# A change to a kernel

A Trainium2 kernel in raw Bass. Each change is traced through the code before it is run; then its result is given, and at the end why.

## The inputs

The reference program's inputs, by name, type and shape:

~~~text
L0_attn_x: float32 [2, 1024, 128]
L0_attn_Wq: float32 [128, 128]
L0_attn_Wk: float32 [128, 128]
L0_attn_Wv: float32 [128, 128]
L0_attn_Wf: float32 [128, 128]
L0_attn_bf: float32 [128]
L0_attn_Wg: float32 [128, 128]
L0_attn_Wout: float32 [128, 128]
L0_attn_gamma: float32 [128]
L0_attn_beta: float32 [128]
L0_ffn_W1: float32 [512, 128]
L0_ffn_b1: float32 [512]
L0_ffn_W2: float32 [128, 512]
L0_ffn_b2: float32 [128]
L1_attn_W_attn: float32 [128, 256]
L1_attn_b_attn: float32 [256]
L1_attn_W_k2: float32 [128, 128]
L1_attn_b_k2: float32 [128]
L1_attn_W_proj: float32 [128, 128]
L1_attn_b_proj: float32 [128]
L1_ffn_Wr: float32 [8, 128]
L1_ffn_br: float32 [8]
L1_ffn_W1: float32 [8, 512, 128]
L1_ffn_b1: float32 [8, 512]
L1_ffn_W2: float32 [8, 128, 512]
L1_ffn_b2: float32 [8, 128]
L2_attn_ln_gamma: float32 [128]
L2_attn_ln_beta: float32 [128]
L2_attn_Wq: float32 [128, 1024]
L2_attn_Wk: float32 [128, 1024]
L2_attn_Wv: float32 [128, 1024]
L2_attn_Wo: float32 [1024, 128]
L2_ffn_w_up: float32 [512, 128]
L2_ffn_w_down: float32 [128, 512]
L3_attn_lmlg: float32 [128]
L3_attn_theta: float32 [128]
L3_attn_last_conv_init: float32 [128]
L3_ffn_norm_g: float32 [128]
L3_ffn_norm_b: float32 [128]
L3_ffn_slot_g: float32 [128]
L3_ffn_slot_b: float32 [128]
L3_ffn_scale: float32 [1]
L3_ffn_slot_embeds: float32 [16, 64, 128]
L3_ffn_Wg: float32 [16, 128, 256]
L3_ffn_bg: float32 [16, 256]
L3_ffn_Wu: float32 [16, 128, 256]
L3_ffn_bu: float32 [16, 256]
L3_ffn_Wd: float32 [16, 256, 128]
L3_ffn_bd: float32 [16, 128]
~~~

## The kernel

This version passes the check below. Parts that the changes do not touch are left out, as marked.

~~~python
from contextlib import ExitStack
import numpy as np
import concourse.bass as bass
from concourse import mybir
F32 = mybir.dt.float32
F32R = mybir.dt.float32r
BF16 = mybir.dt.bfloat16
ALU = mybir.AluOpType
ACT = mybir.ActivationFunctionType
AX = mybir.AxisListType.X
P = 128
D = 128
BATCH, SEQ = 2, 1024
TOK = BATCH * SEQ
NT = TOK // P
TPB = SEQ // P
CH = 512
NCH = TOK // CH
TPC = CH // P
DFF = 4 * D
MFF = DFF // P
# ... lines 22 to 24 left out
ds = bass.ds
class Stage:
# ... lines 27 to 35 left out
    def sb(self, name, shape, dt=F32):
        return self.stack.enter_context(self.nc.sbuf_tensor(f"{self.name}_{name}", shape, dt))
    def ps(self, name, shape, dt=F32):
        return self.stack.enter_context(self.nc.psum_tensor(f"{self.name}_{name}", shape, dt))
    def sem(self, name):
        self.sems.append(self.nc.alloc_semaphore(name=f"{self.name}_{name}"))
        return self.sems[-1]
class Chain:
    def __init__(self, eng, sem, first=0):
        self.eng, self.sem, self.first, self.n = eng, sem, first, 0
# ... lines 46 to 62 left out
def wait(eng, sem, value):
    if not (isinstance(value, int) and value <= 0):
        eng.wait_ge(sem, at_turn(value))
# ... lines 66 to 70 left out
def normalise(nc, C, name, src, dst, dstT=None, again=None, gamma=None, beta=None, columns=None, tiles=NT):
    HALF = tiles // 2
    with Stage(nc, name) as S:
# ... lines 74 to 78 left out
        turned = S.ps("turned", [P, tiles // TPC, CH])
# ... lines 80 to 132 left out
                def _(pe):
                    for g in range(tiles // TPC):
                        pe.wait_ge(normed, g + 1)
                        for k in range(TPC):
                            mm = pe.transpose(turned[:, g, k * P:(k + 1) * P], dst[:, g * TPC + k, :], C.ident[:, :])
                        mm.then_inc(turned_ok, 1)
                @block.scalar
                def _(act):
                    for g in range(tiles // TPC):
                        act.wait_ge(turned_ok, g + 1)
                        at = slice(g * CH, (g + 1) * CH)
                        if columns is None:
                            act.copy(dstT[:, at], turned[:, g, :]).then_inc(stored, 1)
                        else:
                            act.activation(dstT[:, at], turned[:, g, :], ACT.Identity, bias=columns[:, 1:2],
                                           scale=columns[:, 0:1]).then_inc(stored, 1)
def begin(nc, C, I, E, blank, weights, pairs, X):
    NW = 2 * len(weights)
    with Stage(nc, "begin") as S:
        raw = S.sb("raw", [P, NW, DFF])
# ... lines 153 to 161 left out
        turned = S.ps("turned", [P, NW, DFF])
# ... lines 163 to 243 left out
            def _(act):
                for k, (W1, W2, floor, up, down) in enumerate(weights):
                    act.wait_ge(turned_ok, 2 * k + 1)
                    act.copy(up[:, :], turned[:, 2 * k, :])
            @block.tensor
            def _(pe):
                pe.wait_ge(made, 3)
                pe.wait_ge(summed, NW)
                pe.matmul(total[:, 0:NW], C.ones[:, :], rows[:, :], start=True, stop=True).then_inc(totalled, 1)
                for w in range(NW):
                    pe.wait_ge(signed_ok, w + 1)
                    for m in range(MFF):
                        mm = pe.transpose(turned[:, w, m * P:(m + 1) * P], sign[:, w, m * P:(m + 1) * P], C.ident[:, :])
                    mm.then_inc(turned_ok, 1)
def ffn(nc, C, name, X, xnT, up, down, b1, b2, fetch=None):
    with Stage(nc, name) as S:
        xT = [S.sb(f"xT_{part}", [P, TOK], F32R) for part in ("high", "low")]
        whole = S.sb("whole", [P, MFF, CH])
        hidden = [[S.sb(f"hidden{k}_{part}", [P, MFF, CH], F32R) for part in ("high", "low")] for k in range(2)]
        outT = [S.sb(f"outT{k}", [P, CH]) for k in range(2)]
        p_up = S.ps("p_up", [P, MFF, CH])
        p_down = S.ps("p_down", [P, CH])
        p_turn = S.ps("p_turn", [P, CH])
        up_ready = S.sem("up_ready")
# ... lines 268 to 271 left out
        with nc.Block() as block:
            if fetch is not None:
                @block.sync
                def _(sp):
                    fetch(sp)
            @block.tensor
            def _(pe):
# ... lines 279 to 286 left out
                def turn(c):
                    wait(pe, out_copied, c + 1)
                    wait(pe, added, c)
                    for t in range(TPC):
                        mm = pe.transpose(p_turn[:, t * P:(t + 1) * P], outT[c % 2][:, t * P:(t + 1) * P], C.ident[:, :])
                    mm.then_inc(turned_ok, 1)
# ... lines 293 to 325 left out
            def _(dve):
# ... lines 327 to 332 left out
                def split(c):
                    at = slice(c * CH, (c + 1) * CH)
                    wait(dve, x_high, c + 1)
                    dve.tensor_tensor(xT[1][:, at], xnT[:, at], xT[0][:, at].bitcast(F32), ALU.subtract).then_inc(x_split, 1)
                split(0)
                split(1)
                for c in range(NCH):
                    for m in range(MFF):
                        wait(dve, high_done, c * MFF + m + 1)
# ... lines 342 to 347 left out
                    dve.tensor_scalar(outT[c % 2][:, :], p_down[:, :], b2, None, ALU.add).then_inc(out_copied, 1)
# ... lines 349 to 351 left out
def ffn_rms(nc, C, name, X, xnT, up, down, fetch=None):
    G = NT // TPC
    with Stage(nc, name) as S:
        xT = [S.sb(f"xT_{part}", [P, TOK], F32R) for part in ("high", "low")]
        whole = [S.sb(f"whole{k}", [P, DFF]) for k in range(3)]
        square = [S.sb(f"square{k}", [P, DFF]) for k in range(2)]
        turned = [S.sb(f"turned{k}", [P, DFF]) for k in range(2)]
        sums, root, scale = S.sb("sums", [P, NT]), S.sb("root", [P, NT]), S.sb("scale", [P, NT])
        p_up = [S.ps(f"p_up{k}", [P, CH]) for k in range(2)]
        p_turn = [S.ps(f"p_turn{k}", [P, CH]) for k in range(2)]
        p_out = [S.ps(f"p_out{k}", [P, CH]) for k in range(2)]
        x_high, x_low = S.sem("x_high"), S.sem("x_low")
        up_ready, gelu_done, squared = S.sem("up_ready"), S.sem("gelu_done"), S.sem("squared")
        turn_ready, copied, down_done, added = S.sem("turn_ready"), S.sem("copied"), S.sem("down_done"), S.sem("added")
        own_pool, scale_ready = S.sem("own_pool"), S.sem("scale_ready")
        with nc.Block() as block:
            if fetch is not None:
                @block.sync
                def _(sp):
                    fetch(sp)
            @block.tensor
            def _(pe):
                def up_product(n):
# ... lines 375 to 378 left out
                    mm.then_inc(up_ready, 1)
                def turn(n):
                    wait(pe, gelu_done, n + 1)
                    wait(pe, copied, n - 1)
                    for m in range(MFF):
                        mm = pe.transpose(p_turn[n % 2][:, m * P:(m + 1) * P], whole[n % 3][:, m * P:(m + 1) * P], C.ident[:, :])
                    mm.then_inc(turn_ready, 1)
# ... lines 386 to 401 left out
            def _(act):
                def split(c):
                    at = slice(c * CH, (c + 1) * CH)
                    act.copy(xT[0][:, at], xnT[:, at]).then_inc(x_high, 1)
                def gelu(n):
                    wait(act, up_ready, n + 1)
                    wait(act, turn_ready, n - 2)
                    wait(act, squared, n - 2)
                    act.activation(whole[n % 3][:, :], p_up[n % 2][:, :], ACT.Gelu).then_inc(gelu_done, 1)
                def sum_squares(n):
                    wait(act, gelu_done, n + 1)
                    act.activation(square[n % 2][:, :], whole[n % 3][:, :], ACT.Square, accum_out=sums[:, n:n + 1]).then_inc(squared, 1)
# ... lines 414 to 423 left out
            def _(pool):
                chain = Chain(pool, own_pool)
                for g in range(G):
                    at = slice(g * TPC, (g + 1) * TPC)
                    wait(pool, squared, (g + 1) * TPC)
                    chain.step(pool.tensor_scalar(root[:, at], sums[:, at], 1.0 / DFF, None, ALU.mult))
                    chain.step(pool.tensor_tensor(root[:, at], root[:, at], C.half[:, 0:TPC], ALU.pow))
                    chain.step(pool.tensor_scalar(root[:, at], root[:, at], RMS_EPS, 2.0, ALU.add, ALU.mult))
                    pool.tensor_tensor(scale[:, at], root[:, at], C.neg_one[:, 0:TPC], ALU.pow).then_inc(scale_ready, 1)
            @block.vector
            def _(dve):
                def split(c):
                    at = slice(c * CH, (c + 1) * CH)
                    wait(dve, x_high, c + 1)
                    dve.tensor_tensor(xT[1][:, at], xnT[:, at], xT[0][:, at].bitcast(F32), ALU.subtract).then_inc(x_low, 1)
                def copy_turned(n):
                    wait(dve, turn_ready, n + 1)
                    wait(dve, down_done, n - 1)
                    dve.tensor_copy(turned[n % 2][:, :], p_turn[n % 2][:, :]).then_inc(copied, 1)
# ... lines 443 to 465 left out
def fetch_scan(sp, I, G):
    for n in G.W:
        sp.dma_start(G.W[n][:, :], I[f"L0_attn_{n}"]).then_inc(G.loaded, 16)
    sp.dma_start(G.bf[:, :], I["L0_attn_bf"].unsqueeze(1)).then_inc(G.loaded, 16)
    sp.dma_start(G.gamma[:, :], I["L0_attn_gamma"].partition_broadcast(P)).then_inc(G.loaded, 16)
    sp.dma_start(G.beta[:, :], I["L0_attn_beta"].partition_broadcast(P)).then_inc(G.loaded, 16)
# ... lines 472 to 480 left out
                def _(dve):
                    dve.wait_ge(G.loaded, 16 * 9)
                    for j in range(HD):
                        for rep, w in ((krep_w, W["Wk"]), (qrep_w, W["Wq"])):
                            dve.tensor_copy(rep[:, j, :].rearrange("p (h i) -> p h i", i=HD),
                                            w[:, j:D:HD].unsqueeze(2).to_broadcast([P, H, HD]))
# ... lines 487 to 489 left out
def scan_over_tokens(nc, C, S, W, bf, krep_w, qrep_w, xnT, mixed):
# ... lines 491 to 497 left out
    p_out = S.ps("p_out", [P, SEQ])
# ... lines 499 to 506 left out
    with nc.Block() as block:
# ... lines 508 to 544 left out
        def _(act):
            with act.Fori(0, BATCH) as b:
                act.wait_ge(vk_done, b * HD)
                act.wait_ge(v_ready, b + 1)
                act.copy(vT[:, :], p_k[0][:, :]).then_inc(v_stored, 1)
                act.wait_ge(f_ready, b + 1)
                act.activation(gT[:, :], p_q[:, :], ACT.Sigmoid, bias=bf[:, 0:1]).then_inc(g_stored, 1)
                act.wait_ge(summed, (b + 1) * HD)
                act.copy(mixed[:, ds(b * TPB, TPB), :], p_out[:, :].rearrange("p (t d) -> p t d", d=D)
                         ).then_inc(out_stored, 1)
# ... lines 555 to 572 left out
def gate_and_project(nc, C, X, xnT, mixed, Wg, Wout):
    G = NT // TPC
    with Stage(nc, "gate") as S:
# ... lines 576 to 579 left out
        p_turn = S.ps("p_turn", [P, 2, CH])
        p_proj = S.ps("p_proj", [P, 2, CH])
        gate_ready, gate_done = S.sem("gate_ready"), S.sem("gate_done")
        gated_done, turned, turned_stored = S.sem("gated_done"), S.sem("turned"), S.sem("turned_stored")
        projected, added = S.sem("projected"), S.sem("added")
        with nc.Block() as block:
            @block.tensor
            def _(pe):
# ... lines 588 to 596 left out
                for g in range(G):
# ... lines 598 to 604 left out
                    mm.then_inc(turned, 1)
# ... lines 606 to 614 left out
            def _(act):
                for g in range(G):
                    act.wait_ge(gate_ready, g + 1)
                    act.activation(gate[:, g * TPC:(g + 1) * TPC, :],
                                   p_gate[:, g % 2, :].rearrange("p (t d) -> p t d", d=D), ACT.Silu).then_inc(gate_done, 1)
                    act.wait_ge(turned, g + 1)
                    act.copy(gatedT[:, g * CH:(g + 1) * CH], p_turn[:, g % 2, :]).then_inc(turned_stored, 1)
            @block.vector
            def _(dve):
                for g in range(G):
                    t = slice(g * TPC, (g + 1) * TPC)
                    dve.wait_ge(gate_done, g + 1)
                    dve.tensor_tensor(gated[:, t, :], gate[:, t, :], mixed[:, t, :], ALU.mult).then_inc(gated_done, 1)
                    dve.wait_ge(projected, g + 1)
                    dve.tensor_tensor(X[:, t, :], X[:, t, :], p_proj[:, g % 2, :].rearrange("p (t d) -> p t d", d=D),
                                      ALU.add).then_inc(added, 1)
NEXP = 8
NSL = (TOK + NEXP * (P - 1)) // P
ROW = D + 1
class Experts:
# ... lines 635 to 641 stand in the diff
        self.rank = S.sb("rank", [P, NEXP])
        self.before = S.sb("before", [P, P])
        self.same = S.sb("same", [P, NEXP, NT])
        self.multiples = S.sb("multiples", [P, NT])
        self.tiles = S.sb("tiles", [P, NSL])
        self.rows = {n: nc.dram_tensor(f"moe_{n}_rows", [NSL * P, ROW], F32, kind="Internal") for n in "ab"}
        self.results = nc.dram_tensor("moe_results", [TOK + NSL * P, D], F32, kind="Internal")
        self.fetched, self.blanked = S.sem("fetched"), S.sem("blanked")
def fetch_experts(sp, I, E, raw1, raw2):
    for e in range(0, NEXP, 2):
        two = slice(e, e + 2)
# ... lines 653 to 693 stand in the diff
    LOADS = -(-NSL // GROUP)
    with Stage(nc, name) as S:
        sent_rows = S.sb("sent_rows", [P, NT, ROW])
        logits = S.sb("logits", [P, NT, NEXP])
        best = S.sb("best", [P, NT])
# ... lines 699 to 712 left out
        begun = S.sb("begun", [1, NSL, NEXP])
        owner = S.sb("owner", [1, NSL])
        owner_index = S.sb("owner_index", [1, NSL + 1], I32)
        x_rows = S.sb("x_rows", [P, NSL, ROW])
        xT = S.sb("xT", [P, NSL * P])
        whole = [S.sb(f"whole{k}", [P, DFF]) for k in range(2)]
        hidden = [S.sb(f"hidden{k}", [P, DFF]) for k in range(2)]
        result = [S.sb(f"result{k}", [P, D]) for k in range(4)]
# ... lines 721 to 737 stand in the diff
            def _(sp):
                sp.wait_ge(scattered, 16 * NT)
                for g in range(LOADS):
                    js = slice(g * GROUP, min((g + 1) * GROUP, NSL))
                    sp.dma_start(x_rows[:, js, :], rows[js.start * P:js.stop * P, :].rearrange("(j p) w -> p j w", p=P)
# ... lines 743 to 756 stand in the diff
                    pool.indirect_dma_start(rows[:, :], bass.IndirectOffsetOnAxis(ap=slot_index[:, t:t + 1], axis=0),
                                            sent_rows[:, t, :], None).then_inc(scattered, 16)
                for j in range(NSL):
                    pool.wait_ge(result_done, j + 1)
                    pool.indirect_dma_start(results[:, :], bass.IndirectOffsetOnAxis(
                        ap=x_rows[:, j, D:ROW].bitcast(U32), axis=0), result[j % 4][:, :], None).then_inc(returned[j % 4], 16)
            @block.tensor
            def _(pe):
                def turn_x(g):
                    pe.wait_ge(x_loaded[g], 16)
                    wait(pe, x_stored, g - 1)
                    for j in range(g * GROUP, min((g + 1) * GROUP, NSL)):
                        mm = pe.transpose(p_x[g % 2][:, j % GROUP * P:(j % GROUP + 1) * P], x_rows[:, j, 0:D], C.ident[:, :])
                    mm.then_inc(x_turned, 1)
# ... lines 771 to 790 stand in the diff
                for t in range(NT):
                    mm = pe.matmul(p_x[0][:, t * NEXP:(t + 1) * NEXP], xnT[:, t * P:(t + 1) * P], E.WrT[:, :],
                                   start=True, stop=True)
                mm.then_inc(logits_ready, 1)
                pe.wait_ge(summed, 1)
                pe.matmul(p_up[1][:, 0:NEXP], C.ones[:, :], upto[:, :, NT - 1], start=True, stop=True).then_inc(totals, 1)
                pe.wait_ge(summed, 2)
# ... lines 798 to 803 stand in the diff
                up(0)
                turn_x(1)
# ... lines 806 to 812 stand in the diff
                        down(j - 1)
                down(NSL - 1)
            @block.scalar
            def _(act):
                def store_x(g):
                    act.wait_ge(x_turned, g + 1)
                    js = slice(g * GROUP * P, min((g + 1) * GROUP, NSL) * P)
                    act.copy(xT[:, js], p_x[g % 2][:, 0:js.stop - js.start]).then_inc(x_stored, 1)
# ... lines 821 to 832 stand in the diff
            def _(dve):
                chain = Chain(dve, own)
                dve.wait_ge(logits_ready, 1)
                chain.step(dve.tensor_tensor(logits[:, :, :], p_x[0][:, 0:NT * NEXP].rearrange("p (t e) -> p t e", e=NEXP),
                                             per_feature(E.br[:, :], NT), ALU.add))
# ... lines 838 to 848 left out
                chain.step(dve.tensor_copy(count[:, :], p_up[1][:, 0:NEXP]))
                chain.step(dve.tensor_tensor(more[:, :, :], count[:, :].unsqueeze(2).to_broadcast([P, NEXP, NT]),
                                             E.multiples[:, :].unsqueeze(1).to_broadcast([P, NEXP, NT]), ALU.is_gt))
# ... lines 852 to 856 left out
                chain.step(dve.tensor_tensor(place[:, :, :], p_up[0][:, 0:P].rearrange("p (e t) -> p e t", e=NEXP),
                                             offset[:, :].unsqueeze(2).to_broadcast([P, NEXP, NT]), ALU.add))
                chain.step(dve.tensor_tensor(place[:, :, :], place[:, :, :], pick[:, :, :], ALU.mult))
                chain.step(dve.tensor_reduce(slot[:, :], place[:, :, :].rearrange("p e t -> p t e"), AX, ALU.add))
                dve.tensor_copy(slot_index[:, :], slot[:, :]).then_inc(slotted, 1)
                chain.step(dve.tensor_tensor(begun[:, :, :], E.tiles[0:1, :].unsqueeze(2).to_broadcast([1, NSL, NEXP]),
                                             begins[0:1, :].unsqueeze(1).to_broadcast([1, NSL, NEXP]), ALU.is_ge))
# ... lines 864 to 879 stand in the diff
                    if j + 1 < NSL:
                        add_bias(j + 1)
# ... lines 882 to 890 stand in the diff
NP = 3
VW = HD + 1
PAIRS = ((0, 0), (0, 1), (0, 2), (1, 0), (1, 1), (2, 0))
KR = len(PAIRS) * HD
# ... lines 895 to 899 left out
class QuadSets:
    def __init__(self, M, parts):
        self.parts = parts
        self.q = M.sb("qs", [P, SETS, 2, SEQ], BF16)
        self.k = M.sb("ks", [P, SETS, 2, SEQ], BF16)
# ... lines 905 to 934 left out
def project_and_split(nc, C, I, xn, xnT, parts, V, both, sets, out_bias, shifted, masks, halves, ident16):
    PAIR = float(np.array([0x3F803F80], np.uint32).view(np.float32)[0])
    SCALE = float(HD) ** -0.5
    with Stage(nc, "mix1_proj") as S:
# ... lines 939 to 953 left out
        with nc.Block() as block:
            @block.sync
            def _(sp):
                sp.dma_start(W[:, 0:2, :].rearrange("p a d -> p (a d)"), I["L1_attn_W_attn"]).then_inc(loaded, 16)
                sp.dma_start(W[:, 2, :], I["L1_attn_W_k2"]).then_inc(loaded, 16)
                sp.dma_start(bias[:, 0:2], I["L1_attn_b_attn"].rearrange("(a p) -> p a", p=P),
                             allow_slow_non_contiguous=True).then_inc(loaded, 16)
                sp.dma_start(bias[:, 2:3], I["L1_attn_b_k2"].unsqueeze(1)).then_inc(loaded, 16)
                sp.dma_start(out_bias[:, :], I["L1_attn_b_proj"].partition_broadcast(P)).then_inc(loaded, 16)
                sp.dma_start(shifted[0:112, :, :], xn[1:113, :, :]).then_inc(shifted_ok, 16)
                sp.dma_start(shifted[112:127, :, :], xn[113:128, :, :]).then_inc(shifted_ok, 16)
                sp.dma_start(shifted[127:128, 0:NT - 1, :], xn[0:1, 1:NT, :]).then_inc(shifted_ok, 16)
                sp.dma_start(shifted[127:128, NT - 1, :], xn[0:1, 0, :]).then_inc(shifted_ok, 16)
                for n, name in enumerate(("q", "k", "k2")):
                    sp.wait_ge(split, NCH * (n + 1))
                    for a in range(NP):
                        for b in range(BATCH):
                            sp.dma_start(parts[name][a, :, b * H:(b + 1) * H, :].rearrange("d h s -> h d s"),
                                         split_part(a, n, slice(b * SEQ, (b + 1) * SEQ))).then_inc(sent[n], 16)
                    if name == "k":
                        sp.wait_ge(ones_set, 2)
                        for k in range(2):
                            sp.wait_ge(sent[k], 16 * NP * BATCH)
                        fetch_quad(sp, sets, 0)
                fetch_quad(sp, sets, 1)
                sp.wait_ge(sent[2], 16 * NP * BATCH)
                sp.wait_ge(shifted_ok, 64)
            @block.tensor
            def _(pe):
                pe.wait_ge(loaded, 80)
                for n in range(3):
                    for c in range(NCH):
                        i = n * NCH + c
                        if i >= 2:
                            pe.wait_ge(stored, i - 1)
                        pe.matmul(p[:, i % 2, :], W[:, n, :], xnT[:, c * CH:(c + 1) * CH],
                                  start=True, stop=True).then_inc(ready, 1)
            @block.scalar
            def _(act):
                act.wait_ge(biased, 1)
                for i in range(N):
# ... lines 995 to 998 left out
                    if i == 2 * NCH:
                        act.wait_ge(sent[0], 16 * NP * BATCH)
# ... lines 1001 to 1062 left out
def causal_attention(nc, C, X, sets, out_bias, V, Y, shifted, masks, halves, ident16):
# ... lines 1064 to 1074 left out
    with Stage(nc, "mix1_a") as S:
# ... lines 1076 to 1093 left out
        with nc.Block() as block:
# ... lines 1095 to 1234 left out
            def _(dve):
# ... lines 1236 to 1249 left out
                def split_max(m):
                    whole = part_max[:, :, :, 0:TPB]
# ... lines 1252 to 1291 left out
def project_out(nc, C, I, X, Y):
    G = NT // TPC
    with Stage(nc, "mix1_out") as S:
        W = S.sb("W", [P, D])
        totalT = S.sb("totalT", [P, TOK])
        p_turn = S.ps("p_turn", [P, 2, CH])
        p_out = S.ps("p_out", [P, 2, CH])
        loaded, cleared, summed = S.sem("loaded"), S.sem("cleared"), S.sem("summed")
        turned, stored, ready, added = S.sem("turned"), S.sem("stored"), S.sem("ready"), S.sem("added")
        with nc.Block() as block:
            @block.sync
            def _(sp):
                sp.dma_start(W[:, :], I["L1_attn_W_proj"]).then_inc(loaded, 16)
            @block.gpsimd
            def _(pool):
                for b in range(BATCH):
                    pool.memset(Y[1][0:1, b * TPB, :], 0.0).then_inc(cleared, 1)
            @block.vector
            def _(dve):
                dve.wait_ge(cleared, BATCH)
                for g in range(G):
                    t = slice(g * TPC, (g + 1) * TPC)
                    dve.tensor_tensor(Y[0][:, t, :], Y[0][:, t, :], Y[1][:, t, :], ALU.add).then_inc(summed, 1)
                for g in range(G):
                    t = slice(g * TPC, (g + 1) * TPC)
                    dve.wait_ge(ready, g + 1)
                    dve.tensor_tensor(X[:, t, :], X[:, t, :], p_out[:, g % 2, :].rearrange("p (t d) -> p t d", d=D),
                                      ALU.add).then_inc(added, 1)
            @block.tensor
            def _(pe):
                def turn(g):
                    pe.wait_ge(summed, g + 1)
                    if g >= 2:
                        pe.wait_ge(stored, g - 1)
                    for k in range(TPC):
                        mm = pe.transpose(p_turn[:, g % 2, k * P:(k + 1) * P], Y[0][:, g * TPC + k, :], C.ident[:, :])
                    mm.then_inc(turned, 1)
# ... lines 1329 to 1342 left out
            def _(act):
                for g in range(G):
                    act.wait_ge(turned, g + 1)
                    act.copy(totalT[:, g * CH:(g + 1) * CH], p_turn[:, g % 2, :]).then_inc(stored, 1)
# ... lines 1347 to 1372 left out
def alibi_heads(nc, C, I, G, xnT, X):
# ... lines 1374 to 1376 left out
    with Stage(nc, "mix2_h") as S:
# ... lines 1378 to 1387 left out
        turned = [S.sb(f"turned{c}", [P, TPB, CH]) for c in range(2)]
# ... lines 1389 to 1405 left out
        with nc.Block() as block:
            @block.sync
            def _(sp):
                for u in range(3, HEADS):
                    wait(sp, o_added, (u - 3) * 2)
                    fetch_head(sp, I, G, u)
# ... lines 1412 to 1432 left out
            def _(pe):
# ... lines 1434 to 1471 left out
                def turn(u, t):
# ... lines 1473 to 1685 left out
            def _(act):
                chain = Chain(act, own_act)
                chain.step(act.activation(gamma[:, :], lmlg, ACT.Exp))
                act.activation(gamma[:, :], gamma[:, :], ACT.Exp, scale=-1.0).then_inc(decayed, 1)
                act.wait_ge(reduced, 1)
                act.activation(re_c[:, :], angle[:, :], ACT.Sin).then_inc(cos_done, 1)
# ... lines 1692 to 1720 left out
            def _(pool):
                chain = Chain(pool, own_pool)
                pool.wait_ge(past_done, 1)
                chain.step(pool.tensor_tensor(y0[:, :, :], x0, per_feature(past0[:, :], TPB), ALU.add))
                chain.step(pool.tensor_tensor(y0[:, :, :], y0[:, :, :], x0, ALU.mult))
                pool.tensor_tensor(X[:, 0:TPB, :], X[:, 0:TPB, :], y0[:, :, :], ALU.add)
# ... lines 1727 to 1731 left out
MSF = SFF // P
# ... lines 1733 to 1735 left out
        self.raw = S.sb("raw", [P, ST, D])
# ... lines 1737 to 1742 left out
        self.fetched = S.sem("fetched")
# ... lines 1744 to 1757 left out
def slot_directions(nc, C, E, se_parts):
    with Stage(nc, "slots") as S:
# ... lines 1760 to 1763 left out
        with nc.Block() as block:
            @block.vector
            def _(dve):
                dve.tensor_scalar(gamma[:, :], C.row["L3_ffn_slot_g"], C.scale[:, 0:1], None, ALU.mult)
                dve.tensor_scalar(beta[:, :], C.row["L3_ffn_slot_b"], C.scale[:, 0:1], None, ALU.mult)
                dve.wait_ge(E.fetched, 16 * SLOT_FETCHES)
            @block.tensor
            def _(pe):
                pe.wait_ge(E.fetched, 16 * SLOT_FETCHES)
                pe.transpose(p_b[:, 0:2 * SE * MSF], E.b_rows[:, :], C.ident[0:2 * SE * MSF, 0:2 * SE * MSF]
                             ).then_inc(b_turned, 1)
            @block.scalar
            def _(act):
                act.wait_ge(b_turned, 1)
                act.copy(E.b_cols[:, :], p_b[:, 0:2 * SE * MSF])
        normalise(nc, C, "slots_norm", E.raw, E.raw, seT, gamma=gamma[:, :], beta=beta[:, :], tiles=ST)
        with nc.Block() as block:
            @block.scalar
            def _(act):
                act.copy(se_parts[0][:, :], seT[:, :]).then_inc(high_done, 1)
            @block.vector
            def _(dve):
                dve.wait_ge(high_done, 1)
                dve.tensor_tensor(se_parts[1][:, :], seT[:, :], se_parts[0][:, :].bitcast(F32), ALU.subtract)
# ... lines 1788 to 1795 left out
def softmax_apply(nc, C, name, into, X, xn, xnT, x_parts, se_parts, slotsT, eout):
# ... lines 1797 to 1807 left out
    with Stage(nc, name) as S:
# ... lines 1809 to 1811 left out
        turned = [S.sb(f"turned{k}", [P, SEQ]) for k in range(2)]
# ... lines 1813 to 1821 left out
        with nc.Block() as block:
            @block.tensor
            def _(pe):
# ... lines 1825 to 1837 left out
                def turn(i):
                    wait(pe, exp_done, i + 1)
                    for h in range(2):
                        wait(pe, t_second if h else t_first, i)
                        for j in range(TPC):
                            at = (h * TPC + j) * P
                            mm = pe.transpose(p_t[h][:, j * P:(j + 1) * P], e[i % 2][:, at:at + P], C.ident[:, :])
                        mm.then_inc(t_ready, 1)
# ... lines 1846 to 1879 left out
            def _(act):
                def split(c):
                    at = slice(c * CH, (c + 1) * CH)
                    act.copy(x_parts[0][:, at], xnT[:, at]).then_inc(x_high, 1)
# ... lines 1884 to 1889 left out
                def store_turned(i):
                    wait(act, t_ready, 2 * i + 1)
                    wait(act, w_ready, i - 1)
                    act.copy(turned[i % 2][:, 0:CH], p_t[0][:, :]).then_inc(t_first, 1)
# ... lines 1894 to 1912 left out
            def _(dve):
# ... lines 1914 to 1923 left out
                def store_turned(i):
                    wait(dve, t_ready, 2 * i + 2)
                    wait(dve, w_ready, i - 1)
                    dve.tensor_copy(turned[i % 2][:, CH:SEQ], p_t[1][:, :]).then_inc(t_second, 1)
# ... lines 1928 to 1958 left out
def slot_experts(nc, C, E, name, slotsT, eout):
    K = 4
    with Stage(nc, name) as S:
        gate = [S.sb(f"gate{k}", [P, MSF, P]) for k in range(K)]
        hidden = [S.sb(f"hidden{k}", [P, MSF, P]) for k in range(K)]
        p_up = [S.ps(f"p_up{k}", [P, 2, MSF, P]) for k in range(K)]
        p_out = [S.ps(f"p_out{k}", [P, CH]) for k in range(2)]
        up_ready, gate_done, hidden_done = S.sem("up_ready"), S.sem("gate_done"), S.sem("hidden_done")
# ... lines 1967 to 1970 left out
        with nc.Block() as block:
            @block.tensor
            def _(pe):
                def up(e):
                    wait(pe, hidden_done, e - K + 1)
# ... lines 1976 to 1979 left out
                    mm.then_inc(up_ready, 1)
                def down(t):
                    wait(pe, hidden_done, 2 * t + 2)
# ... lines 1983 to 2000 left out
            def _(act):
                for e in range(SE):
                    wait(act, up_ready, e + 1)
                    wait(act, hidden_done, e - K + 1)
                    for m in range(MSF):
                        ins = act.activation(gate[e % K][:, m, :], p_up[e % K][:, 0, m, :], ACT.Gelu, bias=bias(0, e, m))
                    ins.then_inc(gate_done, 1)
            @block.vector
            def _(dve):
                def finish(t):
                    wait(dve, down_done, t + 1)
                    dve.tensor_tensor(eout[:, :, t, :], p_out[t % 2][:, 0:BATCH * D].rearrange("p (b d) -> p b d", d=D),
                                      E.bd[:, t, :].unsqueeze(1).to_broadcast([P, BATCH, D]), ALU.add).then_inc(stored, 1)
                for e in range(SE):
# ... lines 2015 to 2019 left out
                    ins.then_inc(hidden_done, 1)
# ... lines 2021 to 2023 left out
def build_program(nc, I, out):
    with ExitStack() as stack:
        class C:
            pass
        def sb(name, shape, dt=F32):
            return stack.enter_context(nc.sbuf_tensor(name, shape, dt))
        C.ident = sb("ident", [P, P])
        C.ones = sb("ones", [P, P])
        C.zeros = sb("zeros", [P, P])
        C.half = sb("half", [P, NT])
        C.neg_half = sb("neg_half", [P, NT])
        C.rms_eps = sb("rms_eps", [P, NT])
        C.neg_one = sb("neg_one", [P, NT])
        X = sb("X", [P, NT, D])
        xn = sb("xn", [P, NT, D])
        xnT = sb("xnT", [P, TOK])
        ROWS = ("L3_ffn_norm_g", "L3_ffn_norm_b", "L3_ffn_slot_g",
                "L3_ffn_slot_b", "L3_attn_lmlg", "L3_attn_theta", "L3_attn_last_conv_init")
        C.rows = sb("rows", [P, len(ROWS), D])
        C.row = {r: C.rows[:, n, :] for n, r in enumerate(ROWS)}
        b1, b2 = sb("ffn0_b1", [P, MFF]), sb("ffn0_b2", [D, 1])
        C.scale = sb("scale", [P, 1])
        C.columns = sb("columns", [P, 2])
        C.dist = sb("dist", [P, DIST0 + SEQ])
# ... lines 2048 to 2051 left out
        def layer_norm(name, **kw):
            normalise(nc, C, name, X, xn, xnT, **kw)
        up2, down2 = sb("ffn2_up", [P, DFF], F32R), sb("ffn2_down", [P, MFF, D], F32R)
        with Stage(nc, "moe") as M:
            E = Experts(nc, M)
            with Stage(nc, "ffn0") as S:
                up, down = S.sb("up", [P, DFF], F32R), S.sb("down", [P, MFF, D], F32R)
                blank = S.sb("blank", [P, NSL, ROW])
                raw1, raw2 = S.sb("raw1", [P, NEXP, MFF, D]), S.sb("raw2", [P, NEXP, DFF])
# ... lines 2061 to 2063 left out
                layer_norm("ln0a")
                def fetch_ahead(sp):
                    fetch_scan(sp, I, G)
                    fetch_experts(sp, I, E, raw1, raw2)
                ffn(nc, C, "ffn0a", X, xnT, up, down, b1, b2[:, 0:1], fetch=fetch_ahead)
                layer_norm("ln0b")
# ... lines 2070 to 2078 stand in the diff
            moe_ffn(nc, C, E, "moe_b", X, xn, xnT)
        with Stage(nc, "ffn2") as S:
            layer_norm("ln2a", again="rms")
            G = HeadWeights(nc, S)
            ffn_rms(nc, C, "ffn2a", X, xnT, up2, down2, fetch=lambda sp: fetch_first_heads(sp, I, G))
            layer_norm("ln2b", again="layer", columns=C.columns)
            alibi_attention_mixer(nc, C, I, G, X, xn, xnT)
            with Stage(nc, "ffn3") as T:
                E = SlotExperts(nc, T)
                layer_norm("ln2c", again="rms")
# ... lines 2089 to 2091 left out
                layer_norm("ln3a", again="layer", gamma=C.row["L3_ffn_norm_g"], beta=C.row["L3_ffn_norm_b"])
                soft_moe_ffn(nc, C, E, "ffn3a", X, xn, xnT, se_parts)
# ... lines 2094 to 2098 left out
def store_outputs(nc, X, out):
    with Stage(nc, "store_x") as S:
        stored = S.sem("stored")
        with nc.Block() as block:
            @block.sync
            def _(sp):
                for b in range(BATCH):
                    sp.dma_start(out[b].rearrange("(t p) d -> p t d", p=P),
                                 X[:, b * TPB:(b + 1) * TPB, :]).then_inc(stored, 16)
                sp.wait_ge(stored, 16 * BATCH)
# ... lines 2109 to 2131 left out
~~~

## The check

Each version is built for the chip and then run in the instruction-level simulator with its race detector on. The run must end, and the outputs must be finite and agree with the reference within bounds. A version can fail by a data race, a semaphore race, a deadlock, NaN or inf, wrong values, a read of memory that it has not written, or a refusal by the build. The simulator fills memory that was never written with NaN and refuses most reads of bytes that still belong to an earlier tile.

## Change 1, to the kernel above

~~~diff
--- before.py
+++ after.py
@@ -635,7 +635,7 @@
     def __init__(self, nc, S):
         self.W1T = S.sb("W1T", [P, NEXP, DFF])
         self.W2T = S.sb("W2T", [P, NEXP, MFF, D])
-        self.b1 = S.sb("b1", [P, NEXP * DFF])
+        self.b1 = S.sb("b1", [P, NEXP * MFF])
         self.b2 = S.sb("b2", [P, NEXP * D])
         self.WrT = S.sb("WrT", [P, NEXP])
         self.br = S.sb("br", [P, NEXP])
@@ -653,41 +653,12 @@
         sp.dma_start(raw1[:, two, :, :].rearrange("p e m d -> p (e m) d"),
                      I["L1_ffn_W1"][two].rearrange("e (m p) d -> p (e m) d", p=P)).then_inc(E.fetched, 16)
         sp.dma_start(raw2[:, two, :], I["L1_ffn_W2"][two].rearrange("e d f -> d e f")).then_inc(E.fetched, 16)
-    sp.dma_start(E.b1[:, :], I["L1_ffn_b1"].rearrange("e f -> (e f)").partition_broadcast(P)).then_inc(E.fetched, 16)
+    sp.dma_start(E.b1[:, :], I["L1_ffn_b1"].rearrange("e (m p) -> p (e m)", p=P), allow_slow_non_contiguous=True
+                 ).then_inc(E.fetched, 16)
     sp.dma_start(E.b2[:, :], I["L1_ffn_b2"].rearrange("e d -> (e d)").partition_broadcast(P)).then_inc(E.fetched, 16)
     sp.dma_start(E.WrT[:, :], I["L1_ffn_Wr"].rearrange("e d -> d e"), allow_slow_non_contiguous=True).then_inc(E.fetched, 16)
     sp.dma_start(E.br[:, :], I["L1_ffn_br"].partition_broadcast(P)).then_inc(E.fetched, 16)
-def turn_experts(nc, C, E, raw1, raw2):
-    with Stage(nc, "moe_turn") as S:
-        p = [S.ps(f"p{k}", [P, 2, DFF]) for k in range(2)]
-        turned, first_stored, second_stored = S.sem("turned"), S.sem("first_stored"), S.sem("second_stored")
-        with nc.Block() as block:
-            @block.sync
-            def _(sp):
-                sp.wait_ge(E.blanked, 32)
-            @block.tensor
-            def _(pe):
-                pe.wait_ge(E.fetched, 16 * (NEXP + 4))
-                for e in range(NEXP):
-                    wait(pe, first_stored, e - 1)
-                    wait(pe, second_stored, e - 1)
-                    for w in range(2):
-                        for m in range(MFF):
-                            raw = raw1[:, e, m, :] if w == 0 else raw2[:, e, m * P:(m + 1) * P]
-                            mm = pe.transpose(p[e % 2][:, w, m * P:(m + 1) * P], raw, C.ident[:, :])
-                    mm.then_inc(turned, 1)
-            @block.scalar
-            def _(act):
-                for e in range(NEXP):
-                    act.wait_ge(turned, e + 1)
-                    act.copy(E.W1T[:, e, :], p[e % 2][:, 0, :]).then_inc(first_stored, 1)
-            @block.vector
-            def _(dve):
-                for e in range(NEXP):
-                    dve.wait_ge(turned, e + 1)
-                    dve.tensor_copy(E.W2T[:, e, :, :].rearrange("p m d -> p (m d)"), p[e % 2][:, 1, :]
-                                    ).then_inc(second_stored, 1)
-def moe_ffn(nc, C, E, name, X, xn, xnT):
+def moe_ffn(nc, C, E, name, X, xn, xnT, raw=None):
     U32, I32 = mybir.dt.uint32, mybir.dt.int32
     rows, results = E.rows[name[-1]], E.results
     GROUP = 4
@@ -721,17 +692,18 @@
         y = S.sb("y", [P, NT, D])
         p_x = [S.ps(f"p_x{k}", [P, CH]) for k in range(2)]
         p_up = [S.ps(f"p_up{k}", [P, CH]) for k in range(2)]
-        p_turn = [S.ps(f"p_turn{k}", [P, CH]) for k in range(2)]
-        p_out = [S.ps(f"p_out{k}", [P, CH]) for k in range(2)]
+        p_weights = S.ps("p_weights", [P, 2, DFF])
+        p_out = S.ps("p_out", [P, 2, CH])
+        weights_turned, first_stored, second_stored = S.sem("weights_turned"), S.sem("first_stored"), S.sem("second_stored")
         numbered, logits_ready, own, picked, summed = (S.sem("numbered"), S.sem("logits_ready"), S.sem("own"),
                                                        S.sem("picked"), S.sem("summed"))
         totals, ranks, copied, slotted, owned = (S.sem("totals"), S.sem("ranks"), S.sem("copied"), S.sem("slotted"),
                                                  S.sem("owned"))
         scattered, x_loaded, x_turned, x_stored = (S.sem("scattered"), [S.sem(f"x_loaded{k}") for k in range(LOADS)],
                                                    S.sem("x_turned"), S.sem("x_stored"))
-        up_ready, whole_done, turned, hidden_done = (S.sem("up_ready"), S.sem("whole_done"), S.sem("turned"),
-                                                     S.sem("hidden_done"))
-        out_ready, result_done, y_loaded = S.sem("out_ready"), S.sem("result_done"), S.sem("y_loaded")
+        up_ready, whole_done, hidden_done = S.sem("up_ready"), S.sem("whole_done"), S.sem("hidden_done")
+        out_ready, result_done = S.sem("out_ready"), S.sem("result_done")
+        y_loaded = [S.sem(f"y_loaded{g}") for g in range(NT // TPC)]
         returned = [S.sem(f"returned{k}") for k in range(4)]
         with nc.Block() as block:
             @block.sync
@@ -743,14 +715,15 @@
                                  ).then_inc(x_loaded[g], 16)
                 for k in range(4):
                     sp.wait_ge(returned[k], 16 * len(range(k, NSL, 4)))
-                for b in range(BATCH):
-                    sp.dma_start(y[:, b * TPB:(b + 1) * TPB, :],
-                                 results[b * SEQ:(b + 1) * SEQ, :].rearrange("(t p) d -> p t d", p=P)).then_inc(y_loaded, 16)
+                for g in range(NT // TPC):
+                    sp.dma_start(y[:, g * TPC:(g + 1) * TPC, :],
+                                 results[g * CH:(g + 1) * CH, :].rearrange("(t p) d -> p t d", p=P)).then_inc(y_loaded[g], 16)
             @block.gpsimd
             def _(pool):
                 pool.iota(sent_rows[:, :, D].bitcast(I32), pattern=[[P, NT]], base=0, channel_multiplier=1
                           ).then_inc(numbered, 1)
                 pool.wait_ge(numbered, 1)
+                pool.wait_ge(E.blanked, 32)
                 pool.wait_ge(copied, NT // TPC)
                 pool.wait_ge(slotted, 1)
                 for t in range(NT):
@@ -771,20 +744,25 @@
                 def up(j):
                     wait(pe, x_stored, j // GROUP + 1)
                     wait(pe, whole_done, j - 1)
-                    pe.matmul(p_up[j % 2][:, :], xT[:, j * P:(j + 1) * P],
-                              E.W1T[:, ds(owners[j], 1), :].rearrange("p e f -> p (e f)"), start=True, stop=True
-                              ).then_inc(up_ready, 1)
-                def turn(j):
-                    wait(pe, whole_done, j + 1)
-                    wait(pe, hidden_done, j - 1)
                     for m in range(MFF):
-                        mm = pe.transpose(p_turn[j % 2][:, m * P:(m + 1) * P], whole[j % 2][:, m * P:(m + 1) * P], C.ident[:, :])
-                    mm.then_inc(turned, 1)
+                        mm = pe.matmul(p_up[j % 2][:, m * P:(m + 1) * P],
+                                       E.W1T[:, ds(owners[j], 1), m * P:(m + 1) * P].rearrange("p e f -> p (e f)"),
+                                       xT[:, j * P:(j + 1) * P], start=True, stop=True)
+                    mm.then_inc(up_ready, 1)
+                def turn_weights(e):
+                    p = p_out if e % 2 else p_weights
+                    wait(pe, first_stored, e - 1)
+                    wait(pe, second_stored, e - 1)
+                    for w in range(2):
+                        for m in range(MFF):
+                            block_of = raw[0][:, e, m, :] if w == 0 else raw[1][:, e, m * P:(m + 1) * P]
+                            mm = pe.transpose(p[:, w, m * P:(m + 1) * P], block_of, C.ident[:, :])
+                    mm.then_inc(weights_turned, 1)
                 def down(j):
                     wait(pe, hidden_done, j + 1)
                     wait(pe, result_done, j - 1)
                     for m in range(MFF):
-                        mm = pe.matmul(p_out[j % 2][:, 0:D], hidden[j % 2][:, m * P:(m + 1) * P],
+                        mm = pe.matmul(p_out[:, j % 2, 0:D], hidden[j % 2][:, m * P:(m + 1) * P],
                                        E.W2T[:, ds(owners[j], 1), m, :].rearrange("p e d -> p (e d)"),
                                        start=(m == 0), stop=(m == MFF - 1))
                     mm.then_inc(out_ready, 1)
@@ -798,6 +776,12 @@
                 pe.matmul(p_up[0][:, 0:P], E.before[:, :], pick[:, :, :].rearrange("p e t -> p (e t)"), start=True, stop=False)
                 pe.matmul(p_up[0][:, 0:P], C.ones[:, :], earlier[:, :, :].rearrange("p e t -> p (e t)"), start=False, stop=True
                           ).then_inc(ranks, 1)
+                if raw is not None:
+                    pe.wait_ge(E.fetched, 16 * (NEXP + 4))
+                    for e in range(NEXP):
+                        turn_weights(e)
+                    wait(pe, first_stored, NEXP)
+                    wait(pe, second_stored, NEXP)
                 pe.wait_ge(owned, 1)
                 owners = [pe.value_load(owner_index[0:1, j:j + 1], min_val=0, max_val=NEXP - 1) for j in range(NSL)]
                 turn_x(0)
@@ -806,7 +790,6 @@
                 for j in range(NSL):
                     if j + 1 < NSL:
                         up(j + 1)
-                    turn(j)
                     if j % GROUP == 1 and j // GROUP + 2 < LOADS:
                         turn_x(j // GROUP + 2)
                     if j:
@@ -821,12 +804,16 @@
                 for g in range(NT // TPC):
                     t = slice(g * TPC, (g + 1) * TPC)
                     act.copy(sent_rows[:, t, 0:D], xn[:, t, :]).then_inc(copied, 1)
+                if raw is not None:
+                    for e in range(NEXP):
+                        act.wait_ge(weights_turned, e + 1)
+                        act.copy(E.W1T[:, e, :], (p_out if e % 2 else p_weights)[:, 0, :]).then_inc(first_stored, 1)
                 store_x(0)
                 store_x(1)
                 for j in range(NSL):
-                    act.wait_ge(turned, j + 1)
+                    act.wait_ge(whole_done, j + 1)
                     wait(act, out_ready, j - 1)
-                    act.activation(hidden[j % 2][:, :], p_turn[j % 2][:, :], ACT.Relu).then_inc(hidden_done, 1)
+                    act.activation(hidden[j % 2][:, :], whole[j % 2][:, :], ACT.Relu).then_inc(hidden_done, 1)
                     if j % GROUP == 1 and j // GROUP + 2 < LOADS:
                         store_x(j // GROUP + 2)
             @block.vector
@@ -864,16 +851,23 @@
                 chain.step(dve.tensor_reduce(owner[:, :], begun[:, :, :], AX, ALU.add))
                 dve.tensor_scalar(owner_index[:, 0:NSL], owner[:, :], -1.0, None, ALU.add).then_inc(owned, 1)
                 dve.wait_ge(owned, 1)
+                if raw is not None:
+                    for e in range(NEXP):
+                        dve.wait_ge(weights_turned, e + 1)
+                        dve.tensor_copy(E.W2T[:, e, :, :].rearrange("p m d -> p (m d)"), (p_out if e % 2 else p_weights)[:, 1, :]
+                                        ).then_inc(second_stored, 1)
                 owners = [dve.value_load(owner_index[0:1, j:j + 1], min_val=0, max_val=NEXP - 1) for j in range(NSL)]
                 def add_bias(j):
                     dve.wait_ge(up_ready, j + 1)
-                    wait(dve, turned, j - 1)
-                    dve.tensor_tensor(whole[j % 2][:, :], p_up[j % 2][:, :], E.b1[:, ds(owners[j] * DFF, DFF)], ALU.add
+                    wait(dve, hidden_done, j - 1)
+                    dve.tensor_tensor(whole[j % 2][:, :].rearrange("p (m t) -> p m t", t=P),
+                                      p_up[j % 2][:, :].rearrange("p (m t) -> p m t", t=P),
+                                      E.b1[:, ds(owners[j] * MFF, MFF)].unsqueeze(2).to_broadcast([P, MFF, P]), ALU.add
                                       ).then_inc(whole_done, 1)
                 def finish(j):
                     dve.wait_ge(out_ready, j + 1)
                     wait(dve, returned[j % 4], 16 * (j // 4))
-                    dve.tensor_tensor(result[j % 4][:, :], p_out[j % 2][:, 0:D], E.b2[:, ds(owners[j] * D, D)], ALU.add
+                    dve.tensor_tensor(result[j % 4][:, :], p_out[:, j % 2, 0:D], E.b2[:, ds(owners[j] * D, D)], ALU.add
                                       ).then_inc(result_done, 1)
                 add_bias(0)
                 for j in range(NSL):
@@ -882,9 +876,9 @@
                     if j:
                         finish(j - 1)
                 finish(NSL - 1)
-                dve.wait_ge(y_loaded, 16 * BATCH)
-                for b in range(BATCH):
-                    t = slice(b * TPB, (b + 1) * TPB)
+                for g in range(NT // TPC):
+                    t = slice(g * TPC, (g + 1) * TPC)
+                    dve.wait_ge(y_loaded[g], 16)
                     dve.scalar_tensor_tensor(out=X[:, t, :], in0=y[:, t, :], scalar=0.5, in1=X[:, t, :],
                                              op0=ALU.mult, op1=ALU.add)
 UNITS = BATCH * H
@@ -2070,9 +2064,8 @@
                 gated_scan_mixer(nc, C, G, X, xn, xnT)
                 layer_norm("ln0c")
                 ffn(nc, C, "ffn0b", X, xnT, up, down, b1, b2[:, 0:1])
-                turn_experts(nc, C, E, raw1, raw2)
-            layer_norm("ln1a")
-            moe_ffn(nc, C, E, "moe_a", X, xn, xnT)
+                layer_norm("ln1a")
+                moe_ffn(nc, C, E, "moe_a", X, xn, xnT, raw=(raw1, raw2))
             layer_norm("ln1b")
             stacked_attention_mixer(nc, C, I, X, xn, xnT)
             layer_norm("ln1c")
~~~

### Trace

1. The diff, in order.
   - `E.b1` shrinks from `[P, 4096]` to `[P, 32]`, and its DMA becomes a strided load `e (m p) -> p (e m)`.
   - `turn_experts` is removed, with its waits on `E.blanked` (SP) and `E.fetched` (PE) and the end of its block.
   - `moe_ffn` gains `raw`. `p_turn` goes, `p_weights` arrives as `[P, 2, DFF]`, and `p_out` becomes one tensor. There are three new semaphores, and `y_loaded` becomes a list of four.
   - Pool gains `wait_ge(E.blanked, 32)`.
   - `up` swaps its operands, `turn` goes, and `turn_weights` and a conditional weights phase arrive on PE, ACT and DVE.
   - Relu reads `whole` instead of PSUM, `add_bias` broadcasts, and `y` arrives in four groups.
   - The `moe_a` call moves inside the `ffn0` stage.

2. Space. NSL = (2048 + 8·127)//128 = 23. PSUM is p_x 2 + p_up 2 + p_weights 2 + p_out 2 = 8 banks, exactly full as before. In SBUF, `moe_a` now lives beside raw1 and raw2 (16 KiB each) and blank (23·129·4 = 11868 B). The `ffn` stage already ran beside these with 16 + 8 + 32 + 4 = 60 KiB of its own, when b1 still took 16 KiB. The printed large tensors of `moe_ffn` are sent_rows 8256, x_rows 11868, xT 11776, y 8192, whole 4096, hidden 4096 and result 2048, about 49 KiB. The freed b1 leaves room for the small ones.

3. The b1 load. Element (p, e·4+m) takes f = m·128 + p, so each of 32 columns holds one feature block. `ds(owners[j] * MFF, MFF)` with owner 7 covers 28..31, the end of the tensor. The DMA count is 4 pairs × 2 + b1, b2, WrT, br = 12 = NEXP + 4, so 192 remains the full total.

4. Orientation of `up`. Stationary `W1T[:, e, m block]` is [d, 128 features] and moving `xT` is [d, 128 tokens], so `p_up` holds [feature, token] per m. The bias is then per partition and m, broadcast over t. `down` uses `hidden[:, m block]` as [feature, token] against `W2T[.., m, :]`, which contracts features. The four `start=True` matmuls of one bank are complete single groups on disjoint columns, so clearing written-bits loses no sum.

5. Buffers of the main loop.
   - j=0: `up(0)` has no whole_done wait, `add_bias(0)` sets whole_done 1, ACT waits 1 and sets hidden_done 1, `down(0)` waits 1.
   - j=2: `up(2)` waits whole_done 1, freeing p_up[0]. `add_bias(2)` waits hidden_done 1, so ACT has finished whole[0]. ACT waits out_ready 1, so `down(0)` has read hidden[0].
   - j=22: `add_bias` waits hidden_done 21, that is slot 20 finished; ACT waits out_ready 21.

   The PE issues `up(j+1)` before `down(j-1)`. `up(22)` needs whole_done 21, which needs hidden_done 19 and no later `down`. No cycle appears.

6. The weights phase. e=0 fills p_weights, e=1 fills p_out, and e=2 waits first_stored and second_stored 1. e=7 waits 6, so p_out is free after e=5. ACT reads index 0 and DVE index 1, one bank each, both after the whole group has incremented. PE then waits both at 8 before `down` reuses p_out. DVE reaches its loop after `owned`, which needs `ranks`, issued earlier by PE; ACT arrives after its `copied` steps. No deadlock.

7. Blank rows. Removing the SP wait asks whether a scatter could precede the blanking DMA. Pool now waits `E.blanked` at 32 before its first scatter, and SP loads rows only after `scattered` reaches 16·NT. That order closes the question, for `moe_b` as well.

8. The output loads. Group g reads results rows g·512 to g·512+511 into four tiles of `y` on its own semaphore, after SP has waited all four `returned` totals. DVE waits `y_loaded[g]` at 16. Closed.

9. Which bytes did the removed wait on `E.fetched` protect? It covered all 12 DMAs: raw1, raw2, b1, b2, WrT and br. The new wait `pe.wait_ge(E.fetched, 16 * (NEXP + 4))` stands after the `ranks` matmul. Reads of raw follow it on the PE. DVE reads of b1 and b2 follow `weights_turned` and are ordered through it.

10. Reads earlier than that wait. The PE body, after its function definitions, begins
   `for t in range(NT): mm = pe.matmul(p_x[0][...], xnT[...], E.WrT[:, :], ...)`.
   Sixteen matmuls read `E.WrT`, then `logits_ready` rises. DVE then runs `per_feature(E.br[:, :], NT)` behind only `dve.wait_ge(logits_ready, 1)`. Both tensors are written by the DMAs of `fetch_experts`, issued by SP in the `ffn0a` block, whose increments go only to `E.fetched`. `fetch_experts` ends with the br DMA and has no wait.

11. Could another wait cover them? The calls between are `layer_norm("ln0b")`, `gated_scan_mixer(nc, C, G, X, xn, xnT)`, `ln0c`, `ffn0b` without `fetch`, and `ln1a`. None is given `E`. `G.loaded` is a different semaphore and counts other DMAs. The Pool wait on `E.blanked` covers other DMAs also, and is on another engine. In the former code `turn_experts` made PE wait 192 in an earlier block, so everything later was ordered after the loads.

12. Could SP's issue order or a block end suffice? The Trainium skill's DMA page says that data has landed only when the full semaphore increment has arrived, and that DMAs on one queue or engine give no completion order. Fetch-ahead by a semaphore waited in a later block, as with `dve.wait_ge(G.loaded, 16 * 9)`, shows the code relying on waits. The exit of `Stage` is left out, but the `moe` stage that owns `E` is still open here. Thus the writes of `E.WrT` and `E.br` are unordered with these reads.

13. Weighing. Steps 2 to 8 close. The fault of steps 10 to 12 is structural: on any timing, nothing printed orders the WrT DMA before the first router matmul, although the bytes would probably have landed by then. The race detector should report it before weights or values matter. The forecast is a data race on `E.WrT`, with `E.br` next.

Verdict before the run: it fails with a data race (chance of passing: 9 in 100).

### Result

The version was refused by the build.

~~~text
AssertionError: a register-held lhsT / LDWEIGHTS address is not supported with float32 operands
  line 2068, in build_program: moe_ffn(nc, C, E, "moe_a", X, xn, xnT, raw=(raw1, raw2))
  line 736, in moe_ffn: @block.tensor
  line 788, in _: up(0)
  line 748, in up: mm = pe.matmul(p_up[j % 2][:, m * P:(m + 1) * P],
~~~

## Trying a fix

The message says that a float32 stationary operand (`lhsT`) may not have an address held in a register. The trace ends at line 748, the `pe.matmul` in `up`, called from `up(0)` at line 788. The change swapped the operands, so `E.W1T[:, ds(owners[j], 1), ...]` became `lhsT`; `owners[j]` comes from `value_load`. In `down` the register is only in the moving operand, which was so before and built. A repair must give `up` a fixed stationary address and keep the feature-major product, since `turn` is gone. DVE already holds `owners`, so it can copy the block into one of two fixed tiles, behind `first_stored` at 8 and the `up` that last read that tile. Steps 10 to 12 also hold: `E.WrT` and `E.br` are read before PE waits for `E.fetched`, so that wait moves ahead of the router matmuls.

~~~diff
--- before.py
+++ after.py
@@ -693,4 +693,6 @@
         p_x = [S.ps(f"p_x{k}", [P, CH]) for k in range(2)]
         p_up = [S.ps(f"p_up{k}", [P, CH]) for k in range(2)]
+        chosen = [S.sb(f"chosen{k}", [P, DFF]) for k in range(2)]
+        chosen_ready = S.sem("chosen_ready")
         p_weights = S.ps("p_weights", [P, 2, DFF])
         p_out = S.ps("p_out", [P, 2, CH])
@@ -744,8 +746,9 @@
                 def up(j):
                     wait(pe, x_stored, j // GROUP + 1)
+                    wait(pe, chosen_ready, j + 1)
                     wait(pe, whole_done, j - 1)
                     for m in range(MFF):
                         mm = pe.matmul(p_up[j % 2][:, m * P:(m + 1) * P],
-                                       E.W1T[:, ds(owners[j], 1), m * P:(m + 1) * P].rearrange("p e f -> p (e f)"),
+                                       chosen[j % 2][:, m * P:(m + 1) * P],
                                        xT[:, j * P:(j + 1) * P], start=True, stop=True)
                     mm.then_inc(up_ready, 1)
@@ -767,4 +770,6 @@
                                        start=(m == 0), stop=(m == MFF - 1))
                     mm.then_inc(out_ready, 1)
+                if raw is not None:
+                    pe.wait_ge(E.fetched, 16 * (NEXP + 4))
                 for t in range(NT):
                     mm = pe.matmul(p_x[0][:, t * NEXP:(t + 1) * NEXP], xnT[:, t * P:(t + 1) * P], E.WrT[:, :],
@@ -778,5 +783,4 @@
                           ).then_inc(ranks, 1)
                 if raw is not None:
-                    pe.wait_ge(E.fetched, 16 * (NEXP + 4))
                     for e in range(NEXP):
                         turn_weights(e)
@@ -857,5 +861,10 @@
                         dve.tensor_copy(E.W2T[:, e, :, :].rearrange("p m d -> p (m d)"), (p_out if e % 2 else p_weights)[:, 1, :]
                                         ).then_inc(second_stored, 1)
+                    wait(dve, first_stored, NEXP)
                 owners = [dve.value_load(owner_index[0:1, j:j + 1], min_val=0, max_val=NEXP - 1) for j in range(NSL)]
+                def choose(j):
+                    wait(dve, up_ready, j - 1)
+                    dve.tensor_copy(chosen[j % 2][:, :], E.W1T[:, ds(owners[j], 1), :].rearrange("p e f -> p (e f)")
+                                    ).then_inc(chosen_ready, 1)
                 def add_bias(j):
                     dve.wait_ge(up_ready, j + 1)
@@ -865,4 +874,6 @@
                                       E.b1[:, ds(owners[j] * MFF, MFF)].unsqueeze(2).to_broadcast([P, MFF, P]), ALU.add
                                       ).then_inc(whole_done, 1)
+                    if j + 2 < NSL:
+                        choose(j + 2)
                 def finish(j):
                     dve.wait_ge(out_ready, j + 1)
@@ -870,4 +881,6 @@
                     dve.tensor_tensor(result[j % 4][:, :], p_out[:, j % 2, 0:D], E.b2[:, ds(owners[j] * D, D)], ALU.add
                                       ).then_inc(result_done, 1)
+                choose(0)
+                choose(1)
                 add_bias(0)
                 for j in range(NSL):
~~~

`up` now reads fixed tiles, and `choose(j)` waits for `up(j - 2)` through `up_ready` at j - 1. `choose(0)` and `choose(1)` precede `add_bias(0)`; each later copy follows a bias whose product is already done, so no cycle appears. The tiles add 4 KiB per partition, less than the roughly 16 KiB freed from `E.b1`. The earlier `E.fetched` wait orders `E.WrT` and, through `logits_ready`, `E.br`. Left-out lines and a further build rule remain the risk. Chance of passing: 80 in 100.

The patched version passed the check.

The run confirms that the fixed-address stationary operand builds and that the copies through `chosen` are ordered and give right values in the simulator; the patched version was not run on a chip. The patch cures the fault. It adds a copy per slot to the DVE's in-order stream, and in `moe_a` the router matmuls now wait for all 12 loads; in `moe_b`, where `raw` is `None`, that wait is not issued. Neither the `first_stored` wait nor the moved `E.fetched` wait was tested alone.

## Why change 1 failed

The rule is the message's: a register-held address is refused for a float32 lhsT. `E.W1T` is such a tensor, since `S.sb` gives it the default `F32`. Before the change, `up` had `xT[:, j * P:(j + 1) * P]`, a static address, in that place.

The second fault has its own rule: DMA-written bytes may be read only behind what proves that they have landed, here the full count of their semaphore. Before the change the PE's wait in `turn_experts` gave that order.

On a chip. The build refuses this version, so no program exists and nothing reaches a chip.

The trace in hindsight. Step 4 went wrong. It wrote "Stationary `W1T[:, e, m block]`", turning `ds(owners[j], 1)` into a plain index e, and checked layout, bias and written-bits but not the operand's address. The printed diff puts the register slice in the lhsT place of a float32 tensor, while the old `up` and `down` keep lhsT static; that contrast marked the new form as untested. Step 13's "Steps 2 to 8 close" is therefore false: no step tested that operand's legality. Its forecast that the race detector would report a data race on `E.WrT` was wrong as well, because the build stops before the detector can run.

The second fault, in steps 10 to 12, follows from the printed lines but was never reported by a run, since the build stopped first. The patched version does not have it: in `moe_a`, `pe.wait_ge(E.fetched, 16 * (NEXP + 4))` now stands before the router matmuls, under its own `if raw is not None`, which orders `E.WrT` directly and `E.br` through `logits_ready`. `moe_b` comes in a later block, after that wait.

To carry over. When a change swaps matmul operands, check whether the operand that becomes stationary is float32 and addressed through a loaded register; here the build accepted such an address as the moving operand and refused it as lhsT.
